# A change to a kernel

A Trainium2 kernel in raw Bass. Each change is traced through the code before it is run; then its result is given, and at the end why.

## The kernel

This version passes the check below. Parts that the changes do not touch are left out, as marked.

~~~python
from contextlib import ExitStack
import numpy as np
import concourse.bass as bass
from concourse import mybir
P = 128
F32 = mybir.dt.float32
F32R = mybir.dt.float32r
I32 = mybir.dt.int32
U32 = mybir.dt.uint32
ALU = mybir.AluOpType
ACT = mybir.ActivationFunctionType
AX = mybir.AxisListType.X
PASSES = ((1, 0), (0, 1), (0, 0))
def xattn_moe_kernel(nc, x, ctx_in, mask, qkv_w, proj_w, proj_b, ln1_g, ln1_b, w_qkv, b_qkv, w_o, b_o,
                     ln2_g, ln2_b, gate_w, gate_b, W1, b1, W2, b2, out):
    B, S, D = x.shape
    M = ctx_in.shape[1]
    E, _, DFF = W1.shape
    DC = D // P
# ... lines 20 to 26 left out
    FT = DFF // P
    NB = B * NT
# ... lines 29 to 37 left out
    with ExitStack() as keep:
        def sb(name, shape, dt=F32, stack=keep):
            return stack.enter_context(nc.sbuf_tensor(name, shape, dt))
# ... lines 41 to 60 left out
        b1_col = sb("b1_col", [P, E * FT])
        tri = sb("before", [P, P])
        ones = sb("ones", [P, P])
        pick = sb("pick", [P, 2, NB, E])
# ... lines 65 to 67 left out
        BT = 2 * P
        BODY = 8
        NBLK = -(-(2 * NB * P // BT + E - 1) // BODY) * BODY
        sorted_in = nc.dram_tensor("sorted_in", ((NBLK + 1) * BT, D), F32).ap()
        sorted_out = nc.dram_tensor("sorted_out", (NBLK * BT, D), F32).ap()
        zeroed = keep.enter_context(nc.semaphore("zeroed"))
        ZR = (NBLK + 1) * BT // P
# ... lines 75 to 79 left out
        def semaphores(stack, names):
            made = {n: stack.enter_context(nc.semaphore(n)) for n in names.split()}
            return made, list(made.values())
# ... lines 83 to 97 left out
        with ExitStack() as st:
# ... lines 99 to 102 left out
            wg_raw = sb("wg_raw", [P, DC, E], stack=st)
            mask_i = sb("mask_i", [P, MT], I32, stack=st)
            mask_f = sb("mask_f", [P, MT], stack=st)
            b1_rows = sb("b1_rows", [E * FT, P], stack=st)
            zeros = sb("zeros", [P, ZC, D], stack=st)
            s, every = semaphores(st, "w_loaded ident_zero ident_ready w_psum w_hi w_lo raw_hi v_loaded own zero_ready tri_one")
            with nc.Block() as block:
                @block.sync
                def _(sp):
                    loads = [
                        (wq_raw[:, :, :], qkv_w.rearrange("(c p) d -> p c d", p=P)),
                        (pj_raw[:, :, :], proj_w.rearrange("(c p) d -> p c d", p=P)),
                        (b1_rows[:, :], b1.rearrange("e (f p) -> (e f) p", p=P)),
                        (wqkv_raw[:, :, :], w_qkv.rearrange("(c p) n -> p c n", p=P)),
                        (wo_raw[:, :, :], w_o.rearrange("(c p) n -> p c n", p=P)),
                        (wg_raw[:, :, :], gate_w.rearrange("(c p) e -> p c e", p=P)),
                    ]
                    for dst, src in loads:
                        sp.dma_start(dst, src).then_inc(s["w_loaded"], 16)
                    sp.wait_ge(s["zero_ready"], 1)
                    zv = sorted_in.rearrange("(p r) d -> p r d", p=P)
                    for z in range(0, ZR, ZC):
                        sp.dma_start(zv[:, z:z + ZC, :], zeros[:, :, :]).then_inc(zeroed, 16)
                    sp.wait_ge(zeroed, 16 * 5)
                    sp.wait_ge(s["w_loaded"], 16 * len(loads))
                @block.scalar
                def _(act):
                    vectors = [
# ... lines 131 to 134 left out
                        (gb_row[:, :], bcast_rows(gate_b, E)),
# ... lines 136 to 142 left out
                    for n, dst in enumerate([M_s] * DC + [WvT_s] * DC + [PT_s] * DC):
                        act.wait_ge(s["w_psum"], n + 1)
                        act.activation(dst[:, 0, n % DC, :], PS[:, n, 0:D], ACT.Copy).then_inc(s["w_hi"], 1)
                    act.wait_ge(s["w_psum"], 3 * DC + 1)
                    act.activation(b1_col[:, :], PS[:, 6, 0:E * FT], ACT.Copy)
                    act.wait_ge(s["v_loaded"], 16 * len(vectors))
                @block.gpsimd
                def _(pool):
                    pool.memset(ident[:, :], 0.0).then_inc(s["ident_zero"], 1)
                    pool.memset(ones[:, :], 1.0).then_inc(s["tri_one"], 1)
                    pool.memset(halves[:, :], -0.5)
                    for e in range(E):
                        pool.memset(iota_e[:, e:e + 1], float(e))
                    pool.wait_ge(s["ident_zero"], 1)
                    pool.affine_select(out=ident[:, :], in_=ident[:, :], compare_op=ALU.not_equal, fill=1.0,
                                       base=0, pattern=[[-1, P]], channel_multiplier=1).then_inc(s["ident_ready"], 1)
                    pool.wait_ge(s["tri_one"], 1)
                    pool.affine_select(out=tri[:, :], in_=ones[:, :], compare_op=ALU.is_gt, fill=0.0,
                                       base=0, pattern=[[1, P]], channel_multiplier=-1)
                    pool.wait_ge(s["w_loaded"], 96)
                    for dst, src in ((Wqkv_s, wqkv_raw), (Wo_s, wo_raw), (Wg_s, wg_raw)):
                        pool.tensor_copy(dst[:, 0], src[:, :, :]).then_inc(s["raw_hi"], 1)
                @block.tensor
                def _(pe):
                    pe.wait_ge(s["ident_ready"], 1)
                    pe.wait_ge(s["w_loaded"], 96)
                    for c in range(DC):
                        for k in range(DC):
                            ins = pe.matmul(PS[:, c, 0:D], wq_raw[:, k, c * P:(c + 1) * P], wq_raw[:, DC + k, :],
                                            start=k == 0, stop=k == DC - 1)
                        ins.then_inc(s["w_psum"], 1)
                    for raw, base, b0 in ((wq_raw, 2 * DC, DC), (pj_raw, 0, 2 * DC)):
                        for c in range(DC):
                            for k in range(DC):
                                ins = pe.transpose(PS[:, b0 + c, k * P:(k + 1) * P],
                                                   raw[:, base + k, c * P:(c + 1) * P], ident[:, :])
                            ins.then_inc(s["w_psum"], 1)
                    pe.transpose(PS[:, 6, 0:E * FT], b1_rows[:, :], ident[0:E * FT, 0:E * FT]).then_inc(s["w_psum"], 1)
                @block.vector
                def _(dve):
                    own = chain(dve, s["own"])
                    dve.memset(zeros[:, :, :], 0.0).then_inc(s["zero_ready"], 1)
                    for n, dst in enumerate([M_s] * DC + [WvT_s] * DC + [PT_s] * DC):
                        dve.wait_ge(s["w_hi"], n + 1)
                        dve.tensor_tensor(dst[:, 1, n % DC, :], PS[:, n, 0:D], dst[:, 0, n % DC, :].bitcast(F32),
                                          ALU.subtract)
                    for n, (dst, src) in enumerate(((Wqkv_s, wqkv_raw), (Wo_s, wo_raw), (Wg_s, wg_raw))):
                        dve.wait_ge(s["raw_hi"], n + 1)
                        dve.tensor_tensor(dst[:, 1], src[:, :, :], dst[:, 0].bitcast(F32), ALU.subtract)
                    dve.wait_ge(s["v_loaded"], 16 * 12)
                    for p, c0, c1 in ((P, 0, MT - 1), (ML, MT - 1, MT)):
                        own(dve.tensor_copy(mask_f[0:p, c0:c1], mask_i[0:p, c0:c1]))
                        dve.tensor_scalar(mask01[0:p, c0:c1], mask_f[0:p, c0:c1], 0.0, None, ALU.not_equal)
            clear(every)
        with ExitStack() as bs:
# ... lines 198 to 202 left out
            def layer_norm(dve, own, src, dst, stats_ready, rstd_ready, n):
# ... lines 204 to 209 left out
                for t in range(NT):
                    ins = dve.tensor_scalar(dst[:, t, :], src[:, t, :], mv[:, t, 0:1], rstd[:, t:t + 1],
                                            ALU.subtract, ALU.mult)
# ... lines 213 to 216 left out
            with nc.Fori(0, B) as b:
                with ExitStack() as st:
# ... lines 219 to 234 left out
                    s, every = semaphores(st, "xq_in ctx_in xr_in stats inv xn_ready own cT_ps cT_hi cT_lo cm_hi cm_lo "
                                              "xT_ps xT_hi xT_lo q_ps q_hi q_lo s_ps s_max p_ready pT_ps pT_hi pT_lo "
                                              "ac_ps ac_inv ac_hi ac_lo t_ps t_hi t_lo y_ps xr_ready pzero")
                    groups = [(g, c) for g in range(MG) for c in range(DC)]
                    xb = x[bass.ds(b, 1)].rearrange("a n d -> (a n) d")
                    cb = ctx_in[bass.ds(b, 1)].rearrange("a n d -> (a n) d")
                    with nc.Block() as block:
                        @block.sync
                        def _(sp):
                            sp.dma_start(xq[:, :, :], xb.rearrange("(t p) d -> p t d", p=P)).then_inc(s["xq_in"], 16)
                            sp.dma_start(cn[:, 0:MT - 1, :], cb[0:(MT - 1) * P, :].rearrange("(t p) d -> p t d", p=P))\
                                .then_inc(s["ctx_in"], 16)
                            sp.dma_start(cn[0:ML, MT - 1, :], cb[(MT - 1) * P:M, :]).then_inc(s["ctx_in"], 16)
                            sp.dma_start(xr[:, :, :].rearrange("p (c r) d -> p c r d", r=2),
                                         xb.rearrange("(c p r) d -> p c r d", p=P, r=2)).then_inc(s["xr_in"], 16)
                            sp.wait_ge(s["xr_in"], 16)
                        @block.gpsimd
                        def _(pool):
                            inverse_root(pool, s["stats"], s["inv"], 1)
                            pool.wait_ge(s["ctx_in"], 32)
                            for t in range(MT):
                                m = mrows(t)
                                pool.tensor_scalar(cm[0:m, 0, t, :], cn[0:m, t, :], mask01[0:m, t:t + 1], None,
                                                   ALU.mult).then_inc(s["cm_hi"], 1)
                            pool.wait_ge(s["xr_in"], 16)
                            for t in range(NT):
                                pool.tensor_tensor(xr[:, t, :], xr[:, t, :], pb_row[:, :], ALU.add).then_inc(s["xr_ready"], 1)
                        @block.tensor
                        def _(pe):
# ... lines 264 to 274 left out
                            for c in range(DC):
# ... lines 276 to 278 left out
                                ins.then_inc(s["xT_ps"], 1)
                            pe.wait_ge(s["xT_lo"], DC)
# ... lines 281 to 332 left out
                            for r in range(2):
                                pe.wait_ge(s["t_lo"], r + 1)
                                for c in range(DC):
                                    product(pe, PS[:, 2 * r + c, 0:D],
                                            lambda a, k: WvT_s[:, a, k, c * P:(c + 1) * P],
                                            lambda a, k: tT[:, a, r, k * D:(k + 1) * D], DC).then_inc(s["y_ps"], 1)
                        @block.scalar
                        def _(act):
                            def round_off(src, dst, ready, n, done):
                                act.wait_ge(ready, n)
                                act.activation(dst, src, ACT.Copy).then_inc(done, 1)
# ... lines 344 to 346 left out
                            for c in range(DC):
                                round_off(bank(4 + c), xnT[:, 0, c, :], s["xT_ps"], c + 1, s["xT_hi"])
                            for c in range(DC):
                                round_off(bank(6 + c), qT[:, 0, c, :], s["q_ps"], c + 1, s["q_hi"])
                            def exp(t):
# ... lines 352 to 354 left out
                                act.activation(pr[:, :], PS[:, 0:MG, :].rearrange("p g n -> p (g n)")[:, 0:M],
                                               ACT.Exp, bias=nb[:, t:t + 1], scale=XSCALE,
                                               accum_out=rs[:, t:t + 1]).then_inc(s["p_ready"], 1)
                            exp(0)
                            for t in range(NT):
# ... lines 360 to 372 left out
                                act.activation(ac[:, 0, t, :], PS[:, 6 + t % 2, 0:D], ACT.Copy,
# ... lines 374 to 376 left out
                        @block.vector
                        def _(dve):
# ... lines 379 to 383 left out
                            def remainder(src, hi, lo, ready, n, done):
                                dve.wait_ge(ready, n)
                                dve.tensor_tensor(lo, src, hi.bitcast(F32), ALU.subtract).then_inc(done, 1)
# ... lines 387 to 391 left out
                            for c in range(DC):
                                remainder(bank(4 + c), xnT[:, 0, c, :], xnT[:, 1, c, :], s["xT_hi"], c + 1, s["xT_lo"])
# ... lines 394 to 402 left out
                            for t in range(MT):
                                m = mrows(t)
                                dve.wait_ge(s["cm_hi"], t + 1)
                                dve.scalar_tensor_tensor(out=cm[0:m, 1, t, :], in0=cn[0:m, t, :],
                                                         scalar=mask01[0:m, t:t + 1],
                                                         in1=cm[0:m, 0, t, :].bitcast(F32), op0=ALU.mult,
                                                         op1=ALU.subtract).then_inc(s["cm_lo"], 1)
                            for t in range(NT):
# ... lines 411 to 423 left out
                                dve.scalar_tensor_tensor(out=ac[:, 1, t, :], in0=PS[:, 6 + t % 2, 0:D],
                                                         scalar=ri[:, t:t + 1], in1=ac[:, 0, t, :].bitcast(F32),
                                                         op0=ALU.mult, op1=ALU.subtract).then_inc(s["ac_lo"], 1)
# ... lines 427 to 430 left out
                            for r in range(2):
                                for c in range(DC):
                                    dve.wait_ge(s["y_ps"], 2 * r + c + 1)
                                    dve.tensor_tensor(x1[:, 2 * c + r, :], PS[:, 2 * r + c, 0:D], xr[:, 2 * c + r, :],
                                                      ALU.add)
                    clear(every)
                with ExitStack() as st:
# ... lines 438 to 455 left out
                    lg = sb("logits", [P, NT, E], stack=st)
# ... lines 457 to 464 left out
                    wa = sb("w_first", [P, NT, E], stack=st)
                    wb = sb("w_second", [P, NT, E], stack=st)
                    wT = sb("w_t", [E, S], stack=st)
                    s, every = semaphores(st, "stats inv hn_ready own hT_ps h32_ready hT_hi hT_lo qk_ps qk_hi qk_lo v_ps v_ready "
# ... lines 469 to 477 left out
                    with nc.Block() as block:
                        @block.sync
                        def _(sp):
# ... lines 481 to 500 left out
                            sp.dma_start(h_rows[bass.ds(b * S, S), :].rearrange("(t p) d -> p t d", p=P), hn[:, :, :])\
                                .then_inc(s["stored"], 16)
                            sp.wait_ge(s["base_ready"], NT)
                            sp.dma_start(base_rows[bass.ds(b * S, S), :].rearrange("(t p) d -> p t d", p=P), x2[:, :, :])\
                                .then_inc(s["stored"], 16)
                            sp.wait_ge(s["stored"], 32)
                        @block.gpsimd
                        def _(pool):
                            pool.memset(Ks[:, :, :].bitcast(F32), 1.0).then_inc(s["ones_ready"], 1)
                            inverse_root(pool, s["stats"], s["inv"], 1)
                            pool.memset(va[:, :, :, DK:32], 1.0)
                            inverse_root(pool, s["stats"], s["inv"], 2)
                            pool.wait_ge(s["h0_ready"], 1)
                            for t in range(NT):
                                pool.tensor_tensor(h0[:, t, :], h0[:, t, :], bo_row[:, :], ALU.add).then_inc(s["h0b"], 1)
                            inverse_root(pool, s["stats"], s["inv"], 3)
                        @block.tensor
                        def _(pe):
                            def turn(src, b0, done):
                                for c in range(DC):
# ... lines 521 to 523 left out
                                    ins.then_inc(done, 1)
# ... lines 525 to 588 left out
                            for t in range(NT):
                                ins = product(pe, PS[:, 6, t * E:(t + 1) * E], lambda a, k: hT[:, a, k, t * P:(t + 1) * P],
# ... lines 591 to 593 left out
                            for t in range(NT):
                                ins = pe.transpose(PS[0:E, 7, t * P:(t + 1) * P], wa[:, t, :], ident[:, :])
# ... lines 596 to 600 left out
                        @block.scalar
                        def _(act):
                            def affine(b0, g, c, ready, n):
                                act.wait_ge(ready, n)
                                act.activation(h32[:, c, :], bank(b0 + c), ACT.Identity, bias=cols[:, g + 1, c:c + 1],
                                               scale=cols[:, g, c:c + 1]).then_inc(s["h32_ready"], 1)
                                act.wait_ge(s["h32_ready"], (g // 2) * DC + c + 1)
                                act.activation(hT[:, 0, c, :], h32[:, c, :], ACT.Copy).then_inc(s["hT_hi"], 1)
                            for c in range(DC):
                                affine(0, 0, c, s["hT_ps"], c + 1)
                            for n in range(2 * DC):
                                act.wait_ge(s["qk_ps"], n + 1)
                                act.activation(qk[:, 0, n, :], bank(2 + n), ACT.Identity, bias=bqk_col[:, n:n + 1])\
                                    .then_inc(s["qk_hi"], 1)
                            def keep_o(g):
                                act.wait_ge(s["pv_done"], NT * (g + 1))
                                act.activation(oT[:, g, :], bank(6), ACT.Copy).then_inc(s["oT_ready"], 1)
                            def round_max(g):
                                act.wait_ge(s["m_ps"], g + 1)
                                act.activation(m2[:, g, 0, :], PS[0:4, 7, :], ACT.Copy, scale=-1.0).then_inc(s["m_hi"], 1)
# ... lines 621 to 633 left out
                            for c in range(DC):
                                act.wait_ge(s["oS_ps"], c + 1)
                                act.activation(oS[:, 0, c, :], bank(4 + c), ACT.Copy).then_inc(s["oS_hi"], 1)
# ... lines 637 to 641 left out
                            act.activation(wT[:, :], PS[0:E, 7, :], ACT.Copy).then_inc(s["wT_ready"], 1)
                        @block.vector
                        def _(dve):
# ... lines 645 to 649 left out
                            def h_lo(n, c):
                                dve.wait_ge(s["hT_hi"], n)
                                dve.tensor_tensor(hT[:, 1, c, :], h32[:, c, :], hT[:, 0, c, :].bitcast(F32), ALU.subtract)\
# ... lines 653 to 655 left out
                            for n in range(2 * DC):
                                dve.wait_ge(s["qk_hi"], n + 1)
                                dve.scalar_tensor_tensor(out=qk[:, 1, n, :], in0=bank(2 + n), scalar=bqk_col[:, n:n + 1],
                                                         in1=qk[:, 0, n, :].bitcast(F32), op0=ALU.add,
                                                         op1=ALU.subtract).then_inc(s["qk_lo"], 1)
# ... lines 661 to 666 left out
                            def max_lo(g):
                                dve.wait_ge(s["m_hi"], g + 1)
                                dve.scalar_tensor_tensor(out=m2[:, g, 1, :], in0=PS[0:4, 7, :], scalar=-1.0,
                                                         in1=m2[:, g, 0, :].bitcast(F32), op0=ALU.mult,
                                                         op1=ALU.subtract).then_inc(s["m_lo"], 1)
# ... lines 672 to 685 left out
                            for c in range(DC):
                                dve.wait_ge(s["oS_hi"], c + 1)
                                dve.tensor_tensor(oS[:, 1, c, :], bank(4 + c), oS[:, 0, c, :].bitcast(F32), ALU.subtract)\
# ... lines 689 to 700 left out
                            for t in range(NT):
                                own(dve.tensor_tensor(lg[:, t, :], PS[:, 6, t * E:(t + 1) * E], gb_row[:, :], ALU.add))
# ... lines 703 to 705 left out
                            dve.tensor_tensor(dd[:, :], top[:, :, 1], top[:, :, 0], ALU.subtract).then_inc(s["d_ready"], 1)
# ... lines 707 to 713 left out
                                own(dve.tensor_scalar(wb[:, t, :], iota_e[:, :], tf[:, t, 1:2], w2c[:, t:t + 1],
                                                      ALU.is_equal, ALU.mult))
                            own(dve.tensor_tensor(wa[:, :, :], wa[:, :, :], wb[:, :, :], ALU.add))
                            dve.engine_nop().then_inc(s["w_ready"], 1)
                            for k, w in enumerate((w1c, w2c)):
                                dve.tensor_copy(gate[:, k, bass.ds(b * NT, NT)], w[:, :])
                                for t in range(NT):
                                    own(dve.tensor_scalar(wb[:, t, :], iota_e[:, :], tf[:, t, k:k + 1], None, ALU.is_equal))
                                own(dve.tensor_copy(pick[:, k, bass.ds(b * NT, NT), :], wb[:, :, :]))
                            for t in range(NT):
                                dve.wait_ge(s["bias_ps"], t + 1)
                                dve.tensor_tensor(x2[:, t, :], PS[:, t, 0:D], x2[:, t, :], ALU.add)\
                                    .then_inc(s["base_ready"], 1)
# ... lines 727 to 733 stand in the diff
                tot = sb("tile_totals", [P, NB, E], stack=st)
                pos = sb("position", [P, NB, E], stack=st)
                run = sb("tiles_before", [P, NB + 1, E], stack=st)
# ... lines 737 to 754 stand in the diff
                        pool.wait_ge(s["slot_ready"], 1)
                        for t in range(NB):
                            for k in range(2):
# ... lines 758 to 763 stand in the diff
                        pe.wait_ge(s["picked_ready"], 1)
                        flat = both[:, :, :].rearrange("p t e -> p (t e)")
                        pe.matmul(PS[:, 0, 0:NB * E], tri[:, :], flat, start=True, stop=True)
                        pe.matmul(PS[:, 1, 0:NB * E], ones[:, :], flat, start=True, stop=True).then_inc(s["rank_ps"], 1)
                    @block.vector
                    def _(dve):
                        own = chain(dve, s["own"])
                        dve.tensor_tensor(both[:, :, :], pick[:, 0], pick[:, 1], ALU.add).then_inc(s["picked_ready"], 1)
                        own(dve.memset(run[:, 0, :], 0.0))
                        dve.wait_ge(s["rank_ps"], 1)
                        own(dve.tensor_copy(tot[:, :, :].rearrange("p t e -> p (t e)"), PS[:, 1, 0:NB * E]))
                        for t in range(NB):
                            own(dve.tensor_tensor(run[:, t + 1, :], run[:, t, :], tot[:, t, :], ALU.add))
                        own(dve.tensor_scalar(nblk[:, :], run[:, NB, :], 0.0, None, ALU.is_gt))
                        for j in range(1, NB * P // BT):
                            own(dve.scalar_tensor_tensor(out=nblk[:, :], in0=run[:, NB, :], scalar=float(j * BT),
                                                         in1=nblk[:, :], op0=ALU.is_gt, op1=ALU.add))
                        own(dve.tensor_copy(end[:, 0:1], nblk[:, 0:1]))
                        for e in range(1, E):
                            own(dve.tensor_tensor(end[:, e:e + 1], end[:, e - 1:e], nblk[:, e:e + 1], ALU.add))
                        own(dve.tensor_tensor(beg[:, :], end[:, :], nblk[:, :], ALU.subtract))
                        own(dve.tensor_scalar(beg[:, :], beg[:, :], float(BT), None, ALU.mult))
                        own(dve.tensor_tensor(pos[:, :, :].rearrange("p t e -> p (t e)"), PS[:, 0, 0:NB * E],
                                              run[:, 0:NB, :].rearrange("p t e -> p (t e)"), ALU.add))
                        own(dve.tensor_tensor(pos[:, :, :], pos[:, :, :], beg[:, :].unsqueeze(1).to_broadcast([P, NB, E]),
                                              ALU.add))
                        for k in range(2):
                            own(dve.tensor_tensor(sl[:, k], pos[:, :, :], pick[:, k], ALU.mult))
                            own(dve.tensor_reduce(sf[:, k, :], sl[:, k], AX, ALU.add))
                        dve.tensor_copy(slot[:, :, :], sf[:, :, :]).then_inc(s["slot_ready"], 1)
                        dve.wait_ge(s["num_ready"], 1)
                        own(dve.tensor_scalar(eb[:, :], num[:, :], end[:, 0:1], None, ALU.is_ge))
# ... lines 796 to 809 stand in the diff
                RING = 3
# ... lines 811 to 863 stand in the diff
                        @block.sync
                        def _(sp):
# ... lines 866 to 892 stand in the diff
                                if k:
                                    pe.wait_ge(s["x_in"], 16 * k)
                                    pe.wait_ge(s["x32_ready"], DC * k)
                                for c in range(DC):
                                    for t in range(TT):
                                        ins = pe.transpose(PS[:, 7, c * BT + t * P:c * BT + (t + 1) * P],
                                                           xs[:, k % 2, t, c * P:(c + 1) * P], ident[:, :])
                                ins.then_inc(s["xT_ps"], 1)
                            def hidden(u):
                                k, f = u // FT, u % FT
                                if f == 0:
                                    pe.wait_ge(s["xT_lo"], DC * (k + 1))
                                    if k:
                                        pe.wait_ge(s["w1_lo"], 4 * k)
                                        pe.wait_ge(s["w2_lo"], k)
                                if u >= RING:
                                    pe.wait_ge(s["hid_ready"], u - RING + 1)
                                product(pe, PS[:, u % RING, 0:BT], lambda a, c: w1s[:, k % 2, a, c, f * P:(f + 1) * P],
                                        lambda a, c: xT[:, k % 2, a, c, :], DC).then_inc(s["hid_ps"], 1)
                            def outputs(u):
                                k, f = u // FT, u % FT
                                pe.wait_ge(s["hid_lo"], u + 1)
                                if f == 0 and k >= 2:
                                    pe.wait_ge(s["y_ready"], TT * (k - 1))
                                for t in range(TT):
                                    for n, (a, c) in enumerate(PASSES):
                                        ins = pe.matmul(PS[:, 3 + 2 * (k % 2) + t, 0:D], hs[:, u % RING, a, t * P:(t + 1) * P],
                                                        w2s[:, k % 2, c, f, :], start=f == 0 and n == 0,
                                                        stop=f == FT - 1 and n == 2)
                                ins.then_inc(s["used"], 1)
                            turn(0)
# ... lines 924 to 930 stand in the diff
                        @block.scalar
                        def _(act):
                            def x_high(k, c):
                                act.wait_ge(s["xT_ps"], k + 1)
                                if k:
                                    act.wait_ge(s["xT_lo"], DC * (k - 1) + c + 1)
                                act.activation(x32[:, c, :], PS[:, 7, c * BT:(c + 1) * BT], ACT.Identity,
                                               bias=cols[:, 3, c:c + 1], scale=cols[:, 2, c:c + 1])\
                                    .then_inc(s["x32_ready"], 1)
                                act.wait_ge(s["x32_ready"], DC * k + c + 1)
                                if k >= 2:
                                    act.wait_ge(s["used"], (k - 1) * FT)
                                act.activation(xT[:, k % 2, 0, c, :], x32[:, c, :], ACT.Copy).then_inc(s["xT_hi"], 1)
                            for c in range(DC):
                                x_high(0, c)
                            for u in range(BODY * FT):
                                k, f = u // FT, u % FT
                                act.wait_ge(s["hid_ps"], u + 1)
# ... lines 949 to 967 stand in the diff
                                dve.wait_ge(s["xT_hi"], DC * k + c + 1)
                                dve.tensor_tensor(xT[:, k % 2, 1, c, :], x32[:, c, :], xT[:, k % 2, 0, c, :].bitcast(F32),
                                                  ALU.subtract).then_inc(s["xT_lo"], 1)
# ... lines 971 to 977 stand in the diff
                            for c in range(DC):
                                x_low(0, c)
                            for u in range(BODY * FT):
                                k, f = u // FT, u % FT
                                dve.wait_ge(s["hid_hi"], u + 1)
                                dve.tensor_tensor(hs[:, u % RING, 1, :], hid[:, u % RING, :],
# ... lines 984 to 993 stand in the diff
                base = sb("base", [P, NB, D], stack=st)
                yg = sb("expert_rows", [P, NB, 2, D], stack=st)
                s, every = semaphores(st, "base_in own stored out_ready")
                got = [st.enter_context(nc.semaphore(f"rows_in_{t}")) for t in range(NB)]
                ov = out.rearrange("b (c p r) d -> p (b c) r d", p=P, r=2)
                with nc.Block() as block:
                    @block.sync
                    def _(sp):
                        sp.dma_start(base[:, :, :], base_rows.rearrange("(t p) d -> p t d", p=P)).then_inc(s["base_in"], 16)
                        for t in range(0, NB, 2):
                            sp.wait_ge(s["out_ready"], t + 2)
                            sp.dma_start(ov[:, t // 2], base[:, t:t + 2, :]).then_inc(s["stored"], 16)
                        sp.wait_ge(s["stored"], 16 * NB // 2)
                    @block.gpsimd
                    def _(pool):
                        for t in range(NB):
                            for k in range(2):
                                pool.indirect_dma_start(
                                    out=yg[:, t, k, :], out_offset=None, in_=sorted_out[:, :],
                                    in_offset=bass.IndirectOffsetOnAxis(ap=slot[:, k, t:t + 1], axis=0))\
                                    .then_inc(got[t], 16)
                    @block.vector
                    def _(dve):
                        own = chain(dve, s["own"])
                        dve.wait_ge(s["base_in"], 16)
                        for t in range(NB):
                            dve.wait_ge(got[t], 32)
                            own(dve.scalar_tensor_tensor(out=base[:, t, :], in0=yg[:, t, 0, :], scalar=gate[:, 0, t:t + 1],
                                                         in1=base[:, t, :], op0=ALU.mult, op1=ALU.add))
                            dve.scalar_tensor_tensor(out=base[:, t, :], in0=yg[:, t, 1, :], scalar=gate[:, 1, t:t + 1],
                                                     in1=base[:, t, :], op0=ALU.mult, op1=ALU.add).then_inc(s["out_ready"], 1)
# ... lines 1025 to 1042 left out
~~~

## The check

Each version is built for the chip and then run in the instruction-level simulator with its race detector on. The run must end, and the outputs must be finite and agree with the reference within bounds. A version can fail by a data race, a semaphore race, a deadlock, NaN or inf, wrong values, a read of memory that it has not written, or a refusal by the build. The simulator fills memory that was never written with NaN and refuses most reads of bytes that still belong to an earlier tile.

## Change 1, to the kernel above

~~~diff
--- before.py
+++ after.py
@@ -727,7 +727,35 @@
                     clear(every)
         with ExitStack() as est:
             slot = sb("slot", [P, 2, NB], U32, stack=est)
-            block_expert = sb("block_expert", [P, NBLK + 1], I32, stack=est)
+            block_expert = sb("block_expert", [P, NBLK + 2], I32, stack=est)
+            w1r = sb("w1_raw", [P, 2, DC, DFF], stack=est)
+            w2r = sb("w2_raw", [P, 2, FT, D], stack=est)
+            w1s = sb("w1_s", [P, 2, 2, DC, DFF], F32R, stack=est)
+            w2s = sb("w2_s", [P, 2, 2, FT, D], F32R, stack=est)
+            b1c = sb("b1_now", [P, 4, FT], stack=est)
+            TT = BT // P
+            PIECE = DC * DFF // 4
+            def expert_of(sp, j):
+                return sp.value_load(block_expert[0:1, bass.ds(j, 1)], min_val=0, max_val=E - 1)
+            def load_weights(sp, e, k, w_in):
+                sp.dma_start(w1r[:, k % 2], W1[bass.ds(e, 1)].rearrange("a (c p) f -> p (a c) f", p=P)).then_inc(w_in, 16)
+                sp.dma_start(w2r[:, k % 2], W2[bass.ds(e, 1)].rearrange("a (c p) d -> p (a c) d", p=P)).then_inc(w_in, 16)
+                sp.dma_start(b1c[:, k % 4, :], b1_col[:, bass.ds(e * FT, FT)]).then_inc(w_in, 16)
+            def piece(ap, i, n=4):
+                size = DC * DFF // n
+                return ap.rearrange("p c f -> p (c f)")[:, i * size:(i + 1) * size]
+            def w1_high(act, k, i, done):
+                act.activation(piece(w1s[:, k % 2, 0], i), piece(w1r[:, k % 2], i), ACT.Copy).then_inc(done, 1)
+            def w1_low(dve, k, i, ready, n, done):
+                dve.wait_ge(ready, n)
+                dve.tensor_tensor(piece(w1s[:, k % 2, 1], i), piece(w1r[:, k % 2], i),
+                                  piece(w1s[:, k % 2, 0], i).bitcast(F32), ALU.subtract).then_inc(done, 1)
+            def w2_high(dve, k, i, done):
+                dve.tensor_copy(piece(w2s[:, k % 2, 0], i, 2), piece(w2r[:, k % 2], i, 2)).then_inc(done, 1)
+            def w2_low(pool, k, ready, n, done):
+                pool.wait_ge(ready, n)
+                pool.tensor_tensor(w2s[:, k % 2, 1], w2r[:, k % 2], w2s[:, k % 2, 0].bitcast(F32), ALU.subtract)\
+                    .then_inc(done, 1)
             with ExitStack() as st:
                 hx = sb("h_all", [P, NB, D], stack=st)
                 both = sb("picked", [P, NB, E], stack=st)
@@ -737,18 +765,28 @@
                 nblk = sb("blocks_of", [P, E], stack=st)
                 end = sb("block_end", [P, E], stack=st)
                 beg = sb("first_row", [P, E], stack=st)
-                num = sb("block_number", [P, NBLK + 1], stack=st)
-                eb = sb("expert_of", [P, NBLK + 1], stack=st)
+                num = sb("block_number", [P, NBLK + 2], stack=st)
+                eb = sb("expert_of", [P, NBLK + 2], stack=st)
                 sl = sb("slot_terms", [P, 2, NB, E], stack=st)
                 sf = sb("slot_f", [P, 2, NB], stack=st)
-                s, every = semaphores(st, "h_in own picked_ready rank_ps num_ready slot_ready scattered")
+                s, every = semaphores(st, "h_in own picked_ready rank_ps num_ready slot_ready scattered "
+                                          "expert_ready w_in0 w_in1 w1_hi w1_lo w2_hi w2_lo")
                 with nc.Block() as block:
                     @block.sync
                     def _(sp):
                         sp.dma_start(hx[:, :, :], h_rows.rearrange("(t p) d -> p t d", p=P)).then_inc(s["h_in"], 16)
+                        sp.wait_ge(s["expert_ready"], 1)
+                        load_weights(sp, expert_of(sp, 0), 0, s["w_in0"])
+                        load_weights(sp, expert_of(sp, 1), 1, s["w_in1"])
+                        sp.wait_ge(s["w_in1"], 48)
+                    @block.scalar
+                    def _(act):
+                        act.wait_ge(s["w_in0"], 48)
+                        for i in range(4):
+                            w1_high(act, 0, i, s["w1_hi"])
                     @block.gpsimd
                     def _(pool):
-                        for j in range(NBLK + 1):
+                        for j in range(NBLK + 2):
                             ins = pool.memset(num[:, j:j + 1], float(j))
                         ins.then_inc(s["num_ready"], 1)
                         pool.wait_ge(s["h_in"], 16)
@@ -758,6 +796,7 @@
                                 pool.indirect_dma_start(
                                     out=sorted_in[:, :], out_offset=bass.IndirectOffsetOnAxis(ap=slot[:, k, t:t + 1], axis=0),
                                     in_=hx[:, t, :], in_offset=None).then_inc(s["scattered"], 16)
+                        w2_low(pool, 0, s["w2_hi"], 2, s["w2_lo"])
                         pool.wait_ge(s["scattered"], 32 * NB)
                     @block.tensor
                     def _(pe):
@@ -796,14 +835,14 @@
                         for e in range(1, E - 1):
                             own(dve.scalar_tensor_tensor(out=eb[:, :], in0=num[:, :], scalar=end[:, e:e + 1],
                                                          in1=eb[:, :], op0=ALU.is_ge, op1=ALU.add))
-                        dve.tensor_copy(block_expert[:, :], eb[:, :])
+                        dve.tensor_copy(block_expert[:, :], eb[:, :]).then_inc(s["expert_ready"], 1)
+                        dve.wait_ge(s["w_in0"], 48)
+                        for i in range(2):
+                            w2_high(dve, 0, i, s["w2_hi"])
+                        for i in range(4):
+                            w1_low(dve, 0, i, s["w1_hi"], i + 1, s["w1_lo"])
                 clear(every)
             with ExitStack() as st:
-                w1r = sb("w1_raw", [P, DC, DFF], stack=st)
-                w2r = sb("w2_raw", [P, FT, D], stack=st)
-                w1s = sb("w1_s", [P, 2, 2, DC, DFF], F32R, stack=st)
-                w2s = sb("w2_s", [P, 2, 2, FT, D], F32R, stack=st)
-                b1c = sb("b1_now", [P, 2, FT], stack=st)
                 xs = sb("sorted_x", [P, 2, BT // P, D], stack=st)
                 x32 = sb("sorted_x_t32", [P, DC, BT], stack=st)
                 xT = sb("sorted_x_t", [P, 2, 2, DC, BT], F32R, stack=st)
@@ -811,53 +850,16 @@
                 hid = sb("hid", [P, RING, BT], stack=st)
                 hs = sb("hid_s", [P, RING, 2, BT], F32R, stack=st)
                 ys = sb("sorted_y", [P, 2, BT // P, D], stack=st)
-                s, every = semaphores(st, "w_in x_in w1_hi w1_lo w2_hi w2_lo xT_ps x32_ready xT_hi xT_lo hid_ps hid_ready "
-                                          "hid_hi hid_lo used y_ps y_ready y_stored")
-                TT = BT // P
-                PIECE = DC * DFF // 4
-                def expert_of(sp, j):
-                    return sp.value_load(block_expert[0:1, bass.ds(j, 1)], min_val=0, max_val=E - 1)
-                def load_weights(sp, e, buf):
-                    sp.dma_start(w1r[:, :, :], W1[bass.ds(e, 1)].rearrange("a (c p) f -> p (a c) f", p=P))\
-                        .then_inc(s["w_in"], 16)
-                    sp.dma_start(w2r[:, :, :], W2[bass.ds(e, 1)].rearrange("a (c p) d -> p (a c) d", p=P))\
-                        .then_inc(s["w_in"], 16)
-                    sp.dma_start(b1c[:, buf, :], b1_col[:, bass.ds(e * FT, FT)]).then_inc(s["w_in"], 16)
+                s, every = semaphores(st, "w_in_0 w_in_1 x_in w1_hi w1_lo w2_hi w2_lo xT_ps x32_ready xT_hi xT_lo hid_ps hid_ready "
+                                          "hid_hi hid_lo used y_ready y_stored_0 y_stored_1")
                 def load_x(sp, j, buf):
                     sp.dma_start(xs[:, buf], sorted_in[bass.ds(j * BT, BT), :].rearrange("(t p) d -> p t d", p=P))\
                         .then_inc(s["x_in"], 16)
-                def piece(ap, i):
-                    return ap.rearrange("p c f -> p (c f)")[:, i * PIECE:(i + 1) * PIECE]
-                def w1_high(act, buf, i):
-                    act.activation(piece(w1s[:, buf, 0], i), piece(w1r[:, :, :], i), ACT.Copy).then_inc(s["w1_hi"], 1)
-                def w1_low(dve, buf, i, n):
-                    dve.wait_ge(s["w1_hi"], n)
-                    dve.tensor_tensor(piece(w1s[:, buf, 1], i), piece(w1r[:, :, :], i),
-                                      piece(w1s[:, buf, 0], i).bitcast(F32), ALU.subtract).then_inc(s["w1_lo"], 1)
-                def w2_split(pool, buf, n):
-                    pool.wait_ge(s["w_in"], 48 * n)
-                    pool.tensor_copy(w2s[:, buf, 0], w2r[:, :, :]).then_inc(s["w2_hi"], 1)
-                    pool.wait_ge(s["w2_hi"], n)
-                    pool.tensor_tensor(w2s[:, buf, 1], w2r[:, :, :], w2s[:, buf, 0].bitcast(F32), ALU.subtract)\
-                        .then_inc(s["w2_lo"], 1)
                 with nc.Block() as block:
                     @block.sync
                     def _(sp):
-                        load_weights(sp, expert_of(sp, 0), 0)
                         load_x(sp, 0, 0)
                         sp.wait_ge(s["x_in"], 16)
-                    @block.gpsimd
-                    def _(pool):
-                        w2_split(pool, 0, 1)
-                    @block.scalar
-                    def _(act):
-                        act.wait_ge(s["w_in"], 48)
-                        for i in range(4):
-                            w1_high(act, 0, i)
-                    @block.vector
-                    def _(dve):
-                        for i in range(4):
-                            w1_low(dve, 0, i, i + 1)
                 clear(every)
                 with nc.Fori(0, NBLK // BODY) as it:
                     with nc.Block() as block:
@@ -866,27 +868,27 @@
                             def store(k):
                                 sp.wait_ge(s["y_ready"], TT * (k + 1))
                                 sp.dma_start(sorted_out[bass.ds((it * BODY + k) * BT, BT), :]
-                                             .rearrange("(t p) d -> p t d", p=P), ys[:, k % 2]).then_inc(s["y_stored"], 16)
+                                             .rearrange("(t p) d -> p t d", p=P), ys[:, k % 2]).then_inc(s[f"y_stored_{k % 2}"], 16)
                             for k in range(BODY):
                                 if k:
                                     sp.wait_ge(s["w1_lo"], 4 * k)
                                     sp.wait_ge(s["w2_lo"], k)
-                                    sp.wait_ge(s["used"], k * FT)
-                                load_weights(sp, expert_of(sp, it * BODY + k + 1), (k + 1) % 2)
+                                load_weights(sp, expert_of(sp, it * BODY + k + 2), k + 2, s[f"w_in_{k % 2}"])
                                 if k:
                                     sp.wait_ge(s["xT_ps"], k)
                                 load_x(sp, it * BODY + k + 1, (k + 1) % 2)
                                 if k:
                                     store(k - 1)
                             store(BODY - 1)
+                            for h in range(2):
+                                sp.wait_ge(s[f"w_in_{h}"], 24 * BODY)
                             sp.wait_ge(s["x_in"], 16 * BODY)
-                            sp.wait_ge(s["y_stored"], 16 * BODY)
+                            for h in range(2):
+                                sp.wait_ge(s[f"y_stored_{h}"], 8 * BODY)
                         @block.gpsimd
                         def _(pool):
                             for k in range(BODY):
-                                if k:
-                                    pool.wait_ge(s["used"], k * FT)
-                                w2_split(pool, (k + 1) % 2, k + 1)
+                                w2_low(pool, k + 1, s["w2_hi"], 2 * (k + 1), s["w2_lo"])
                         @block.tensor
                         def _(pe):
                             def turn(k):
@@ -924,7 +926,7 @@
                             for u in range(BODY * FT + 2):
                                 if u < BODY * FT:
                                     hidden(u)
-                                    if u % FT == 3 and u // FT + 1 < BODY:
+                                    if u % FT == 1 and u // FT + 1 < BODY:
                                         turn(u // FT + 1)
                                 if u >= 2:
                                     outputs(u - 2)
@@ -949,19 +951,18 @@
                                 if u >= RING:
                                     act.wait_ge(s["hid_lo"], u - RING + 1)
                                 act.activation(hid[:, u % RING, :], PS[:, u % RING, 0:BT], ACT.Relu,
-                                               bias=b1c[:, k % 2, f:f + 1]).then_inc(s["hid_ready"], 1)
+                                               bias=b1c[:, k % 4, f:f + 1]).then_inc(s["hid_ready"], 1)
                                 if u >= RING:
                                     act.wait_ge(s["used"], u - RING + 1)
                                 act.wait_ge(s["hid_ready"], u + 1)
                                 act.activation(hs[:, u % RING, 0, :], hid[:, u % RING, :], ACT.Copy).then_inc(s["hid_hi"], 1)
                                 if 2 <= f < 6:
-                                    if f == 2:
-                                        act.wait_ge(s["w_in"], 48 * (k + 1))
-                                        if k:
-                                            act.wait_ge(s["used"], k * FT)
-                                    w1_high(act, (k + 1) % 2, f - 2)
-                                if f >= 6 and k + 1 < BODY:
-                                    x_high(k + 1, f - 6)
+                                    if f == 2 and k:
+                                        act.wait_ge(s[f"w_in_{(k - 1) % 2}"], 48 * ((k + 1) // 2))
+                                        act.wait_ge(s["used"], k * FT)
+                                    w1_high(act, k + 1, f - 2, s["w1_hi"])
+                                if 4 <= f < 6 and k + 1 < BODY:
+                                    x_high(k + 1, f - 4)
                         @block.vector
                         def _(dve):
                             def x_low(k, c):
@@ -971,7 +972,7 @@
                             def keep_y(k):
                                 dve.wait_ge(s["used"], (k + 1) * FT)
                                 if k >= 2:
-                                    dve.wait_ge(s["y_stored"], 16 * (k - 1))
+                                    dve.wait_ge(s[f"y_stored_{k % 2}"], 16 * (k // 2))
                                 for t in range(TT):
                                     dve.tensor_copy(ys[:, k % 2, t, :], PS[:, 3 + 2 * (k % 2) + t, 0:D])\
                                         .then_inc(s["y_ready"], 1)
@@ -984,10 +985,15 @@
                                                   hs[:, u % RING, 0, :].bitcast(F32), ALU.subtract).then_inc(s["hid_lo"], 1)
                                 if f == 2 and k:
                                     keep_y(k - 1)
+                                if 2 <= f < 4:
+                                    if f == 2 and k:
+                                        dve.wait_ge(s[f"w_in_{(k - 1) % 2}"], 48 * ((k + 1) // 2))
+                                        dve.wait_ge(s["used"], k * FT)
+                                    w2_high(dve, k + 1, f - 2, s["w2_hi"])
                                 if 2 <= f < 6:
-                                    w1_low(dve, (k + 1) % 2, f - 2, 4 * k + f - 1)
-                                if f >= 6 and k + 1 < BODY:
-                                    x_low(k + 1, f - 6)
+                                    w1_low(dve, k + 1, f - 2, s["w1_hi"], 4 * k + f - 1, s["w1_lo"])
+                                if 5 <= f < 7 and k + 1 < BODY:
+                                    x_low(k + 1, f - 5)
                             keep_y(BODY - 1)
                     clear(every)
             with ExitStack() as st:
~~~

### Trace

1. The hunks, in order.
- est scope: `block_expert` widens to NBLK + 2. `w1r`, `w2r` gain two slots and `b1c` four; with `w1s`, `w2s` they now live in `est`. Helpers are redefined.
- Scatter stage: `num`, `eb` widen. New semaphores are `expert_ready w_in0 w_in1 w1_hi w1_lo w2_hi w2_lo`. SP loads experts 0 and 1; ACT, DVE and Pool split expert 0.
- Old preload block: reduced to `load_x`. Semaphores become `w_in_0/1` and `y_stored_0/1`; `y_ps` goes.
- Loop SP: weights load two blocks ahead, and the `used` wait is dropped.
- Loop Pool: only `w2_low`; its `w_in` and `used` waits go.
- PE: `turn` moves from f = 3 to f = 1 (bank 7).
- ACT: `b1c[k % 4]`, new `w_in` waits, `x_high` at f = 4, 5.
- DVE: `w2_high` at f = 2, 3, `x_low` at f = 5, 6, per-parity `y_stored`.

2. Sizes. The transpose into bank 6 after 3*DC banks fits DC = 2, D = 256. `x_high(k + 1, f - 6)` for f >= 6 fits FT = 8, DFF = 1024. The wait `16 * 5` on `zeroed` makes (NBLK+1)*2 equal 5*ZC, which fits NBLK = 24 (for instance NB = 16, E = 8). Line 20 onward is left out, so these are inferred.

3. Is there space? Weights per partition: `w1r` 16 KiB, `w2r` 16 KiB, `w1s` 32 KiB, `w2s` 32 KiB, `b1c` 128 B, about 96 KiB, now alive in the last stage too. That stage adds `base` 16 KiB and `yg` 32 KiB, giving 144 KiB. The loop stage adds xs 4, x32 2, xT 8, hid 3, hs 6, ys 4, giving 123 KiB. The `keep` tensors implied by use (M_s, WvT_s, PT_s, Wo_s about 4 KiB each, Wqkv_s about 12, small ones) come to some 35 KiB. About 180 KiB stands against roughly 208 KiB usable, as the Trainium skill's SBUF page gives it. It fits with a margin, on the inferred sizes.

4. Index bounds. The last trip reads `block_expert` at 16 + 7 + 2 = 25 of 26. `eb` is a sum of E - 1 comparisons, so at most E - 1, inside the bound given to `value_load`. `load_x` still ends at block 24 of 25. `piece` for w2 uses DC*DFF//2 = 1024, and FT*D = 2048, so two halves cover it.

5. Preload. DVE writes `block_expert`, increments `expert_ready`; SP waits 1 before `value_load`. ACT and DVE wait `w_in0` 48, the total of three DMAs, so partial counts do no harm. Experts 0 and 1 use separate semaphores. SP waits `w_in1` 48. Every DMA is therefore awaited by some engine before the block closes and `clear(every)` runs. Could Pool block DVE? Pool waits `w2_hi` 2 after the scatters; from Pool DVE needs only `num_ready`, reached earlier. Pool's `scattered` wait comes later in its own stream. No cycle.

6. Raw slots. Step k loads block k+2 into slot k%2. The last readers of that slot split block k, in unit k-1, and finish with `w1_lo` 4k and `w2_lo` k. SP waits exactly those. `w1_lo` covers ACT's read through `w1_hi`; `w2_lo` covers DVE's `w2_high` through `w2_hi`. At k = 0, slot 0 was split before the block boundary. At k = 7 block 9 goes to slot 1; the next trip's unit 0 splits slot 1, after SP waited `w_in_1` 24*8 = 192 = 4*48.

7. `w_in` counts. At k = 1 the wait is `w_in_0` 48, from step 0. At k = 4 it is `w_in_1` 96, steps 1 and 3. At k = 7 it is `w_in_0` 192, steps 0, 2, 4, 6. Can a later load fill the count? The DMA page says two DMAs sharing a semaphore in flight can do that. Step 2 issues only after `w1_lo` 8, produced in unit 1 after both ACT and DVE passed their `w_in_0` waits. The same holds for every parity pair.

8. `b1c`. Step k writes slot (k+2)%4, last read for block k-2. `w1_lo` 4k comes from ACT's w1_high in unit k-1, f = 5, and ACT waits its own `hid_ready` for every relu before that. Ordered. Steps 0 and 1 overwrite blocks 6 and 7 of the previous trip, behind the block boundary. Reads of block 2 onward follow ACT's w_in wait in the preceding unit; blocks 0 and 1 were awaited before the trip.

9. Split destinations. Unit k writes `w1s`, `w2s` slot (k+1)%2, last used by block k-1. ACT and DVE each wait `used` k*8 at f = 2. Pool has no such wait now, but `w2_low` waits `w2_hi` 2(k+1), incremented by DVE after its `used` wait, and the same chain covers Pool's missing `w_in` wait. At k = 0 the other slot is idle behind the boundary.

10. The dropped SP `used` wait also guarded `x_in`. Can load_x(k+1) be in flight while `turn(k)` waits `x_in` 16k? That would be a semaphore race. SP's step k waits `w1_lo` 4k, which needs ACT unit k-1 f = 5, hence `hid_ps` 8(k-1)+6. PE issues hidden(8(k-1)+5) after `turn(k)`, placed behind hidden(8(k-1)+1). The x_in wait has therefore passed. At k = 1: w1_lo 4 needs hidden(5), after turn(1). The xs slot itself is guarded by `xT_ps` k.

11. Early `turn` and deadlock. At u = 8k+1 PE waits `x_in` 16(k+1), fed by SP step k, which needs w1_lo 4k, w2_lo k and xT_ps k, all from unit k-1 or before. SP issues load_x before store(k-1). store(k-1) needs keep_y(k-1), which needs outputs(8k-1), issued right after this turn. No circle. The bank 7 reads are closed by `x32_ready` 2(k+1), both x_high(k) calls having run in unit k-1.

12. x_high at f = 4, 5 needs `xT_ps` k+2, available from u = 8k+1; its xT_lo wait refers to x_low(k), already done, and its `used` wait of 8k was met at f = 2. x_low at f = 5 needs the ACT result of f = 4, and at f = 6 that of f = 5. ACT depends on DVE only three units back. hidden(8(k+1)) still finds `xT_lo` 2(k+2). No circle.

13. keep_y(k) waits `y_stored_{k%2}` 16*(k//2): k = 2 gives 16, store 0; k = 7 gives 48, stores 1, 3, 5. store(k) itself follows `y_ready` from keep_y(k), so no later increment fits the count. The end wait is 64 each, four stores. `y_ps` has no user in this stage.

14. Legality. DVE `tensor_copy` from F32 to F32R is SBUF to SBUF, and DVE already writes F32R remainders. The low part is raw minus the stored high part, so rounding is recovered as before. Pool's new calls touch SBUF only. The Trainium skill does not say how a DVE copy rounds to F32R, which leaves a small doubt.

15. Weighing. The riskiest access is load_x at step k without the `used` wait; `sp.wait_ge(s["w1_lo"], 4 * k)` closes it, through the PE position of `turn`. The raw slots are closed by that line and the `w2_lo` wait. The remaining doubt is space, on inferred sizes. The forecast is that the version passes.

Verdict before the run: it passes the check (chance of passing: 86 in 100).

### Result

The version passed the check.

## Why change 1 passed

A near version failed with a semaphore race:

~~~text
SemaphoreRace: DVE (I-4822) waits for semaphore $223 y_stored >= 96, which can be met by SP (I-2989) (incremented it to 96) and also by SP (I-3029) (incremented it to 112): on hardware the wait may pass after either.
~~~

From that version to this one (the hunks that bear on the fault; 2 others are left out):

~~~diff
--- before.py
+++ after.py
@@ -851,6 +851,6 @@
                 hs = sb("hid_s", [P, RING, 2, BT], F32R, stack=st)
                 ys = sb("sorted_y", [P, 2, BT // P, D], stack=st)
-                s, every = semaphores(st, "w_in x_in w1_hi w1_lo w2_hi w2_lo xT_ps x32_ready xT_hi xT_lo hid_ps hid_ready "
-                                          "hid_hi hid_lo used y_ps y_ready y_stored")
+                s, every = semaphores(st, "w_in_0 w_in_1 x_in w1_hi w1_lo w2_hi w2_lo xT_ps x32_ready xT_hi xT_lo hid_ps hid_ready "
+                                          "hid_hi hid_lo used y_ready y_stored_0 y_stored_1")
                 def load_x(sp, j, buf):
                     sp.dma_start(xs[:, buf], sorted_in[bass.ds(j * BT, BT), :].rearrange("(t p) d -> p t d", p=P))\
@@ -869,10 +869,10 @@
                                 sp.wait_ge(s["y_ready"], TT * (k + 1))
                                 sp.dma_start(sorted_out[bass.ds((it * BODY + k) * BT, BT), :]
-                                             .rearrange("(t p) d -> p t d", p=P), ys[:, k % 2]).then_inc(s["y_stored"], 16)
+                                             .rearrange("(t p) d -> p t d", p=P), ys[:, k % 2]).then_inc(s[f"y_stored_{k % 2}"], 16)
                             for k in range(BODY):
                                 if k:
                                     sp.wait_ge(s["w1_lo"], 4 * k)
                                     sp.wait_ge(s["w2_lo"], k)
-                                load_weights(sp, expert_of(sp, it * BODY + k + 2), k + 2, s["w_in"])
+                                load_weights(sp, expert_of(sp, it * BODY + k + 2), k + 2, s[f"w_in_{k % 2}"])
                                 if k:
                                     sp.wait_ge(s["xT_ps"], k)
@@ -957,5 +959,5 @@
                                 if 2 <= f < 6:
                                     if f == 2 and k:
-                                        act.wait_ge(s["w_in"], 48 * k)
+                                        act.wait_ge(s[f"w_in_{(k - 1) % 2}"], 48 * ((k + 1) // 2))
                                         act.wait_ge(s["used"], k * FT)
                                     w1_high(act, k + 1, f - 2, s["w1_hi"])
@@ -971,5 +973,5 @@
                                 dve.wait_ge(s["used"], (k + 1) * FT)
                                 if k >= 2:
-                                    dve.wait_ge(s["y_stored"], 16 * (k - 1))
+                                    dve.wait_ge(s[f"y_stored_{k % 2}"], 16 * (k // 2))
                                 for t in range(TT):
                                     dve.tensor_copy(ys[:, k % 2, t, :], PS[:, 3 + 2 * (k % 2) + t, 0:D])\
~~~

The place most easily broken is the reuse of `ys[:, k % 2]`. In the near version `keep_y(7)` waits `y_stored` at `16 * (k - 1)` = 96, meant as stores 0 to 5. `store(6)` needs only `y_ready` 14, so it can be in flight beside `store(5)`, and both feed one semaphore. The message names exactly 96 and 112.

This version waits `s[f"y_stored_{k % 2}"], 16 * (k // 2)`. For k = 7 that is `y_stored_1` at 48, stores 1, 3 and 5. The next increment of that semaphore is `store(7)`, which itself waits for `y_ready` from `keep_y(7)`.

The older kernel has the same shared count. There DVE had passed a wait resting on step 7's weight load, issued after `store(5)`, which is likely what covered the older count. Loading two blocks ahead leaves `48 * k` resting on step 6's load, issued before `store(5)`. The wait of k = 6 still follows `turn(7)`, which rests on step 6's `load_x`, issued after `store(4)`.

The deciding rule comes from the message, and the DMA skill page supports it: DMAs in flight together need separate semaphores where a wait counts one, the other's increment is ordered neither after that wait nor after the increments it counted, and no earlier wait already shows the counted one complete. That page also denies FIFO completion per issuing engine, so issue order alone did not protect the older count.

The trace in hindsight. The forecast was right. Step 13 decided it: k = 7 needs 48 from stores 1, 3 and 5, and `store(k)` follows `keep_y(k)`. Step 7 closed the matching `w_in` counts. Step 15 names `load_x` as the riskiest access, while the near run broke at the `y_stored` wait that step 13 had closed. Steps 2 and 3 rest on inferred sizes and left-out tensors; the pass settles that the build found the space. It also settles step 14's doubt about the DVE copy to F32R for this check, not for the chip.

To carry over. When weights are prefetched further ahead, recheck every other DMA count on that queue: a shared semaphore may have been unambiguous only through an ordering that the change removes. One semaphore per buffer slot holds if the slot's next DMA is issued only after the wait on the previous one.
